# A change to a kernel

A Trainium2 kernel in raw Bass for eight cores. Each change is traced through the code before it is run; then its result is given, and at the end why.

## The inputs

From the reference program:

~~~python
kernel_name = 'mk_early_fusion_d4_tok_img1024_r4_436ead'
~~~

The reference program's inputs, by name, type and shape, before any split over the cores:

~~~text
x: float32 [4, 1, 512, 256]
txt: float32 [4, 32, 256]
L0_tok_W_qkv: float32 [256, 768]
L0_tok_b_qkv: float32 [768]
L0_tok_W_out: float32 [256, 256]
L0_tok_b_out: float32 [256]
L0_tok_ln_gamma: float32 [256]
L0_tok_ln_beta: float32 [256]
L0_attn_Wqkv: float32 [768, 256]
L0_attn_Wout: float32 [256, 256]
L0_attn_alpha: float32 [16, 8]
L0_attn_beta: float32 [16, 8]
L0_ffn_t_emb: float32 [4, 256]
L0_ffn_sw1: float32 [256, 512]
L0_ffn_sb1: float32 [512]
L0_ffn_sw3: float32 [256, 512]
L0_ffn_sb3: float32 [512]
L0_ffn_sw2: float32 [512, 256]
L0_ffn_sb2: float32 [256]
L0_ffn_w1: float32 [8, 256, 256]
L0_ffn_b1: float32 [8, 256]
L0_ffn_w2: float32 [8, 256, 256]
L0_ffn_b2: float32 [8, 256]
L1_attn_Wq: float32 [256, 256]
L1_attn_Wk: float32 [256, 256]
L1_attn_Wv: float32 [256, 256]
L1_attn_Wo: float32 [256, 256]
L1_ffn_enc_w: float32 [256, 512]
L1_ffn_enc_b: float32 [512]
L1_ffn_s2c_w: float32 [512, 64]
L1_ffn_s2c_b: float32 [64]
L1_ffn_r_w1: float32 [64, 64]
L1_ffn_r_b1: float32 [64]
L1_ffn_r_w2: float32 [64, 8]
L1_ffn_r_b2: float32 [8]
L1_ffn_e_w1: float32 [8, 64, 256]
L1_ffn_e_b1: float32 [8, 256]
L1_ffn_e_w2: float32 [8, 256, 64]
L1_ffn_e_b2: float32 [8, 64]
L1_ffn_c2s_w: float32 [64, 512]
L1_ffn_c2s_b: float32 [512]
L1_ffn_dec_w: float32 [512, 256]
L1_ffn_dec_b: float32 [256]
L1_ffn_ln_g: float32 [256]
L1_ffn_ln_b: float32 [256]
L2_attn_Wq: float32 [256, 1024]
L2_attn_Wk: float32 [256, 1024]
L2_attn_Wv: float32 [256, 1024]
L2_attn_Wr: float32 [1024, 256]
L2_ffn_ln1_g: float32 [256]
L2_ffn_ln1_b: float32 [256]
L2_ffn_Wqkv: float32 [256, 768]
L2_ffn_bqkv: float32 [768]
L2_ffn_Wo: float32 [256, 256]
L2_ffn_bo: float32 [256]
L2_ffn_ln2_g: float32 [256]
L2_ffn_ln2_b: float32 [256]
L2_ffn_gate_w: float32 [256, 8]
L2_ffn_W1: float32 [8, 256, 1024]
L2_ffn_b1: float32 [8, 1024]
L2_ffn_W2: float32 [8, 1024, 256]
L2_ffn_b2: float32 [8, 256]
L2_ffn_rW1: float32 [256, 1024]
L2_ffn_rb1: float32 [1024]
L2_ffn_rW2: float32 [1024, 256]
L2_ffn_rb2: float32 [256]
L2_ffn_coef_w: float32 [256, 2]
L2_ffn_coef_b: float32 [2]
L3_attn_ln_g: float32 [256]
L3_attn_ln_b: float32 [256]
L3_attn_w_qkv: float32 [768, 256]
L3_attn_b_qkv: float32 [768]
L3_attn_w_ent: float32 [1, 256]
L3_attn_b_ent: float32 [1]
L3_attn_w_out: float32 [256, 256]
L3_attn_b_out: float32 [256]
L3_ffn_w12: float32 [8, 1024, 256]
L3_ffn_w3: float32 [8, 256, 512]
L3_ffn_gate_w: float32 [8, 256]
~~~

## The kernel

This version passes the check below. Parts that the changes do not touch are left out, as marked.

~~~python
import concourse.bass as bass
from concourse import mybir
from collections import namedtuple
from contextlib import ExitStack, contextmanager
from itertools import takewhile
F32 = mybir.dt.float32
BF16 = mybir.dt.bfloat16
F32R = mybir.dt.float32r
ALU = mybir.AluOpType
ACT = mybir.ActivationFunctionType
AX = mybir.AxisListType
P = 128
# ... lines 13 to 15 left out
T = S_IMG + S_TXT
# ... lines 17 to 24 left out
E = 8
BANK = 512
VW = 32
PART_ROWS = 96
MAX_ROW = 96
MAX_PARTS = 2
RING = 6
# ... lines 32 to 61 left out
    at, out = 0, {}
# ... lines 63 to 91 left out
def stage(nc, env, label):
    block, new_sem = env["layer"]
    with ExitStack() as scope:
        def sb(name, shape, dt):
            return scope.enter_context(nc.sbuf_tensor(f"{label}_{name}", shape, dt))
# ... lines 97 to 106 left out
def layer_norm(nc, env, label, src, dst, n, eps, gamma=None, beta=None, add_to=None,
# ... lines 108 to 110 left out
    pieces = [(0, half), (half, n)]
    square, log, rstd, rstd2 = env["square"], env["log"], env["rstd"], env["rstd2"]
    with stage(nc, env, label) as (block, sb, sem):
# ... lines 114 to 137 left out
        def _(pe):
            def projection(i, mc):
                a, b = pieces[i]
# ... lines 141 to 143 left out
            def mean(i):
                a, b = pieces[i]
# ... lines 146 to 151 left out
            def variance(i):
                a, b = pieces[i]
# ... lines 154 to 185 left out
        def _(act):
            act.preload_act_table_set("natural_log_exp_and_others")
            for i, (a, b) in enumerate(pieces):
# ... lines 189 to 208 left out
        def _(dve):
            chain = Chain(dve, step)
            def add(i, mc):
                a, b = pieces[i]
# ... lines 213 to 225 left out
            for i, (a, b) in enumerate(pieces):
# ... lines 227 to 234 left out
            for i, (a, b) in enumerate(pieces):
# ... lines 236 to 262 left out
            if again and dst is not dst2:
                a, b = pieces[1]
# ... lines 265 to 267 left out
        if again and dst is not dst2:
            @block.gpsimd
            def _(pool):
                a, b = pieces[0]
# ... lines 272 to 289 left out
def attention_order(wide, poly, bias, heads, nch, nqch, parts, in_prob, in_smax):
# ... lines 291 to 293 left out
    def maxima(g, h):
        return [] if poly else [("smax", g, h + 1 - in_smax[t], t) for t in range(nqch) if (h + 1) % in_smax[t] == 0]
    def ahead(g):
        out = stacks(g, 0) + stacks(g, 1) + maxima(g, 0) + stacks(g, 2) + maxima(g, 1) + stacks(g, 3)
        return out + (maxima(g, 2) + [("mrow", g, 0)] + maxima(g, 3) if not poly else [])
    def sums(g, t, part):
        last = t == nch - 1 and part == parts[t] - 1
        return [("av", g, t, part)] + ([("ocopy", g)] if last else [])
# ... lines 302 to 306 left out
        before, due = None, []
# ... lines 308 to 331 left out
    else:
        sides = "kqb" if bias else "kq"
        steps += [("dense", side, 0) for side in sides]
        first = ahead(0)
        two = 2 * len(stacks(0, 0))
        steps += [("value", t, 0) for t in range(2)] + first[:two]
        steps += mixed(first[two:], [("value", t, 0) for t in range(2, nch)] +
                       ([] if bias else [("dense", side, 1) for side in sides]))
        deferred = [] if poly else [("mrow", 0, 2)]
        waiting, due, since, to_norm = [], [], 0, []
        for g in range(groups):
            probs = [("prob", g, t, h) for t in range(nch) for h in range(0, heads, in_prob[t])]
# ... lines 344 to 347 left out
            for s in main:
# ... lines 349 to 358 left out
                if t == 0 and h == 1:
                    steps += deferred
                    deferred = [] if poly else [("mrow", g + 1, 2)]
                since += 1
                if waiting and since >= 2 and (t < nch - 1 or g + 1 == groups or nqch > 4 and not poly):
# ... lines 364 to 366 left out
                if h + in_prob[t] == heads:
# ... lines 368 to 379 left out
def attention(nc, env, label, x, n, wqkv, out, causal=False, poly=False, bias=False, wide=False,
# ... lines 381 to 390 left out
    mrows = P if bias else PART_ROWS
# ... lines 392 to 394 left out
    toks, qtoks = windows(n), windows(m)
    nch, nqch = len(toks), len(qtoks)
    hard = causal and not wide
    kind16 = "own" if own else "soft" if wide else "hard"
# ... lines 399 to 408 left out
    def key_end(t):
        return min(P * (t + 1) * n // m, n) if hard else n
    def q_start(t):
        return P * t * m // n if hard else 0
    in_prob = [max(k for k in ((1, 2, 4) if hard else (1,)) if k == 1 or k * (m - q_start(t)) <= BANK)
               for t in range(nch)]
    in_smax = [2 if hard and 2 * key_end(t) <= BANK else 1 for t in range(nqch)]
    steps = attention_order(wide, poly, bias, heads, nch, nqch, [len(q_pieces(t)) for t in range(nch)],
                            in_prob, in_smax)
    block_uses = [heads // k for k in in_prob]
    def probs_of(block_no, h=0):
        g, t = divmod(block_no, nch)
        return g * sum(block_uses) + sum(block_uses[:t]) + -(-h // in_prob[t])
    def columns_of(step):
# ... lines 423 to 425 left out
        if kind == "smax":
            return in_smax[step[3]] * key_end(step[3])
        if kind == "prob":
            return in_prob[step[2]] * (m - q_start(step[2]))
        return {"value": BANK, "mrow": BANK * min(heads, 2), "norm": m, "project": 2 * KC * BANK}[kind]
    place, held_by, ring_at, fills = {}, [None] * RING, 0, [0] * RING
    for step in steps:
# ... lines 433 to 436 left out
        first = ring_at if ring_at + count <= RING else 0
        fills[first] += 1
        before = {held_by[k] for k in range(first, first + count)} - {None}
        place[step[-1]] = first, count, fills[first], sorted(before)
        held_by[first:first + count] = [step[-1]] * count
        ring_at = (first + count) % RING
    def pieces_of(use, a, b):
        first, count, _, _ = place[use]
        w = (b - a) // count
        return [(first + i, a + i * w, a + i * w + w) for i in range(count)]
    def over(use, lo, hi, total):
        first, count, _, _ = place[use]
        return ps[lo:hi, first:first + count, 0:total // count]
# ... lines 450 to 455 left out
    with stage(nc, env, label) as (block, sb, sem):
# ... lines 457 to 459 left out
        k_bufs = groups if paired else 2
        kst = [sb(f"kst{i}", [P, pairs if paired else heads, n], F32R) for i in range(k_bufs)]
        qst = [sb(f"qst{i}", [P, heads, m], F32R) for i in range(2)]
        kst2 = [sb(f"kst2_{i}", [P, heads, n], F32R) for i in range(2)] if wide else kst
        qst2 = [sb(f"qst2_{i}", [P, heads, m], F32R) for i in range(2)] if wide else qst
# ... lines 465 to 497 left out
        def q_by_act(g):
            return g == 0 and not wide and not poly
        def stack_of(h):
            return h // 2 if paired else h
# ... lines 502 to 511 left out
        def mask_parts(pieces, window, stretch):
            start, lo = window
            zero, first, end = (int(k * stretch) for k in (start, start + lo, start + P))
            return [(bank, a, max(a, first), min(b, end), zero) for bank, a, b in pieces if max(a, first) < min(b, end)]
# ... lines 516 to 529 left out
        def _(pe):
# ... lines 531 to 539 left out
            def from_tokens(step, pieces):
                side, use = step[1], step[-1]
                for bank, a, b in pieces:
# ... lines 543 to 547 left out
                    off = (first_key if side == "k" else 0) + ((step[2] * heads + step[3]) * hd if wide else step[2] * P)
                    for c in range(KC):
                        mm = pe.matmul(ps[:, bank, 0:b - a], wqkv[:, c, off:off + P], tokens_of(side, c, a, b),
                                       start=(c == 0), stop=(c == KC - 1))
                return mm
            of_tokens = [(step, pieces_of(step[-1], 0, across(step[1]))) for step in leading]
            for step, pieces in of_tokens:
                if step[1] == "b":
                    from_tokens(step, pieces).then_inc(ready(step[-1])[0], 1)
            for loaded in weights_loaded:
                pe.wait_ge(loaded.sem, loaded.whole)
            if x_ready:
                pe.wait_ge(x_ready.sem, x_ready.half)
            for step, pieces in of_tokens:
                if step[1] != "b" and len(pieces) == 2:
                    from_tokens(step, pieces[:1])
            if x_ready:
                pe.wait_ge(x_ready.sem, x_ready.whole)
            for step, pieces in of_tokens:
                if step[1] != "b":
                    from_tokens(step, pieces[-1:]).then_inc(ready(step[-1])[0], 1)
            first_av = next(k for k, step in enumerate(steps) if step[0] == "av")
            idled = False
            for no, step in enumerate(steps):
                kind, use = step[0], step[-1]
                if no < len(leading):
                    continue
                if kind not in UNPLACED:
                    for earlier in place[use][3]:
                        if no < first_av and not bias and kind_of[earlier][0] == "dense":
                            if x_ready and x_ready.banks and not idled:
                                pe.wait_ge(*x_ready.banks)
                            idled = True
                            keep_busy(pe, env, RING, 6 if nth[earlier] == KC else 3)
                        pe.wait_ge(last_reader[kind_of[earlier]], nth[earlier])
                if kind == "project":
                    project(range(step[1]))
                elif kind == "project_more":
                    project(range(step[1], groups - 1))
                elif kind == "dense":
                    from_tokens(step, pieces_of(use, 0, across(step[1]))).then_inc(ready(use)[0], 1)
                elif kind == "value":
                    _, t, w, _ = step
                    a = toks[t][0]
                    width = 512 if wide else D + (1 if gate else 0)
                    off = 2 * NH * HD2 + w * BANK if wide else 2 * D
                    for c in range(KC):
                        mm = pe.matmul(ps[:, place[use][0], 0:width], x[:, c, a:a + P],
                                       wqkv[:, c, off:off + width], start=(c == 0), stop=(c == KC - 1))
                    mm.then_inc(ready(use)[0], 1)
                elif kind == "stack":
                    _, side, g, h, _ = step
                    head = g * heads + h
                    if not wide and head % 8 == 0:
                        pe.wait_ge(low_ready[side], head // 8 + 1)
                        if bias and side == "q":
                            pe.wait_ge(low_ready["b"], head // 8 + 1)
                    if wide:
                        from_tokens(step, pieces_of(use, 0, across(side))).then_inc(ready(use)[0], 1)
                        continue
                    for bank, a, b in pieces_of(use, 0, across(side)):
                        chain = [(side, 0, high), (side, 1, low)]
                        if bias and side == "q":
                            chain += [("b", 0, high), ("b", 1, low)]
                        for j, (s, no, part) in enumerate(chain):
                            pick = env["pick_parts"]("p" if paired else s, no, head % 8)
                            mm = pe.matmul(ps[0:pick.shape[1], bank, 0:b - a], pick,
                                           part[s][:, head // 8, a:b], start=(j == 0), stop=(j == len(chain) - 1),
                                           skip_group_check=True)
                    mm.then_inc(ready(use)[0], 1)
                elif kind == "smax":
                    _, g, h0, t, _ = step
                    a = qtoks[t][0]
                    if t in (0, in_smax.index(1)):
                        h = h0 + in_smax[t] - 1
                        pe.wait_ge(*k_ready(g, h))
                        pe.wait_ge(q_stacked, g + 1 if wide else g * heads + h + 1)
                        if g < (1 if paired else 2) and h0 == 0:
                            if wide:
                                pe.wait_ge(fixes_loaded[g], 32)
# ... lines 628 to 645 stand in the diff
                    _, g, h, _ = step
                    pe.wait_ge(mparts_ready, g * pairs + h // 2 + 1)
                    for i in range(min(heads, 2)):
                        out16 = ps[:, place[use][0] + i, :].bitcast(BF16)
                        for t, (a, lo) in enumerate(qtoks):
                            mm = pe.transpose(out16[MAX_ROW:MAX_ROW + MAX_PARTS, a + lo:a + P],
                                              mparts[g % 2][lo:P, t, h + i, :], c16("ident")[lo:P, lo:P])
                    mm.then_inc(ready(use)[0], 1)
                elif kind == "prob":
                    _, g, t, h0, _ = step
                    a = toks[t][0]
                    if t == 0:
                        if poly:
                            pe.wait_ge(*k_ready(g, h0))
                            pe.wait_ge(q_stacked, g * heads + h0 + 1)
                        else:
# ... lines 662 to 679 stand in the diff
                    _, g, t, part = step
                    lo = toks[t][1]
                    block_no = g * nch + t
                    if part == 0:
                        if block_no == 0:
                            pe.wait_ge(values_ready if gate else values_read, nch * (2 if wide else 1))
                        pe.wait_ge(masked if poly else exps_ready, probs_of(block_no + 1))
                        earlier = g - (2 if cut == m else 1)
                        if t == 0 and earlier >= 0:
                            pe.wait_ge(sums_copied, earlier + 1)
                    start, stop = t == 0, t == nch - 1
                    i, u, v = q_pieces(t)[part]
                    o = u - (cut if i else 0)
                    for h in range(heads):
                        mm = pe.matmul(ps[sum_rows * h:sum_rows * h + sum_rows, sum_bank(g, i), o:o + v - u],
                                       value[lo:P, t, g * heads + h, :],
                                       prob[lo:P, (block_no % prob_bufs) * heads + h, u:v], start=start, stop=stop,
                                       skip_group_check=True)
                    if part == len(q_pieces(t)) - 1:
                        mm.then_inc(probs_used, 1)
                elif kind == "norm":
                    _, g, _ = step
                    pe.wait_ge(sums_copied, g + 1)
                    if wide:
                        pe.wait_ge(summed, (g + 1) * (nch - 1) * heads)
                    for bank, a, b in pieces_of(use, 0, m):
                        if wide:
                            for h in range(heads):
                                mm = pe.matmul(ps[HD2 * h:HD2 * h + HD2, bank, 0:b - a], c32("mean")[:, 0:HD2],
                                               ksum[:, g % 2, h, a:b], start=True, stop=True, skip_group_check=True)
                            continue
                        mm = pe.matmul(ps[:, bank, 0:b - a], c32("sum_rows"),
                                       osum[:, g % 2, a:b], start=True, stop=True)
                    mm.then_inc(ready(use)[0], 1)
        @block.scalar
        def _(act):
            for step in steps:
                kind, use = step[0], step[-1]
                if kind == "dense":
                    _, side, mc, _ = step
                    act.wait_ge(*ready(use))
                    b = vec({"q": bq, "k": bk, "b": "zero"}[side], mc)
                    act.activation(cut_up(use, high[side][:, mc, :]), over(use, 0, P, across(side)), ACT.Identity, bias=b)\
                        .then_inc(high_ready[side], 1)
                elif kind == "value" and values_by_act:
                    _, t, w, _ = step
                    lo = toks[t][1]
                    act.wait_ge(*ready(use))
                    if not wide:
                        act.wait_ge(set_up, 1)
                    per = BANK // HD2 if wide else NH
                    act.activation(value[lo:P, t, w * per:w * per + per, 0:hd],
                                   ps[lo:P, place[use][0], 0:per * hd].rearrange("p (h d) -> p h d", h=per), ACT.Copy)\
                        .then_inc(values_read, 1)
                elif kind == "value" and gate:
                    _, t, w, _ = step
                    lo = toks[t][1]
                    act.wait_ge(*ready(use))
                    act.activation(gates[lo:P, t:t + 1], ps[lo:P, place[use][0], D:D + 1], ACT.Sigmoid,
                                   bias=row(gate)[lo:P, :]).then_inc(gate_ready, 1)
                elif kind == "stack":
                    _, side, g, h, _ = step
                    if wide:
                        act.wait_ge(*ready(use))
                        b = g % 2
                        dst = kst if side == "k" else qst
                        for i in range(heads):
                            lo = HD2 * i
                            a = act.activation(cut_up(use, dst[b][lo:lo + HD2, i, :]), over(use, lo, lo + HD2, n),
                                               ACT.Copy)
                        a.then_inc(k_high if side == "k" else q_high, 1)
                    elif side == "q" and q_by_act(g):
                        rows = P if bias else PART_ROWS
                        act.wait_ge(*ready(use))
                        act.activation(cut_up(use, qst[0][0:rows, h, :]), over(use, 0, rows, m), ACT.Copy)\
                            .then_inc(q_stacked, 1)
                    elif side == "k":
                        act.wait_ge(*ready(use))
                        rows = HD2 if bias else PART_ROWS
                        act.activation(cut_up(use, kst[g % 2][0:rows, h, :]), over(use, 0, rows, n), ACT.Copy)\
                            .then_inc(k_stacked, 1)
                elif kind == "prob":
                    _, g, t, h, _ = step
                    lo = toks[t][1]
# ... lines 764 to 773 left out
                    func = ACT.Square if poly else ACT.Exp
                    args = {"scale": exp_scale}
                    if poly:
                        args = {"bias": vec("root_half")[lo:P], "scale": exp_scale * 0.5 ** 0.5}
                    a, b = q_start(t), m
                    k = in_prob[t]
# ... lines 780 to 802 left out
                elif kind == "mrow":
# ... lines 804 to 808 left out
                    act.activation(qst2[g % 2][MAX_ROW:MAX_ROW + MAX_PARTS, h:h + k, :],
                                   src[MAX_ROW:MAX_ROW + MAX_PARTS, :, 0:m], ACT.Copy).then_inc(mrows_ready, 1)
                elif kind == "norm":
# ... lines 812 to 815 left out
                    act.activation(cut_up(use, inv[:, :]), over(use, 0, P, m), ACT.Ln,
                                   bias=vec("eps6" if poly else "zero"), scale=float(D) * 2 ** 20 if wide else 1.0)\
# ... lines 818 to 822 left out
        def _(pool):
            chain = Chain(pool, pool_step)
            if wide:
                for i in range(2):
                    fix_k, fix_q = fixes
                    pool.dma_start(kst2[i][HD2:MAX_ROW + MAX_PARTS, :, :], fix_k).then_inc(fixes_loaded[i], 16)
                    pool.dma_start(qst2[i][HD2:MAX_ROW, :, :], fix_q).then_inc(fixes_loaded[i], 16)
# ... lines 830 to 840 left out
            for i in range(2):
# ... lines 842 to 845 left out
                elif not wide and not poly and i == 0:
# ... lines 847 to 850 left out
            for g in range(1, groups if paired else 0):
                if not poly:
# ... lines 853 to 864 left out
            for step in steps:
                kind = step[0]
                if kind == "prob" and wide and step[2]:
                    _, g, t, h, _ = step
                    lo = toks[t][1]
# ... lines 870 to 884 left out
        def _(dve):
# ... lines 886 to 891 left out
            for no, step in enumerate(steps):
# ... lines 893 to 904 left out
                elif kind == "value" and not values_by_act:
                    _, t, w, _ = step
                    lo = toks[t][1]
# ... lines 908 to 919 left out
                elif kind == "stack" and wide:
# ... lines 921 to 923 left out
                    for i in range(heads):
                        lo, other = HD2 * i, HD2 * (1 - i)
                        src = over(use, lo, lo + HD2, n)
                        if side == "k":
                            high_part, low_part = kst[b][lo:lo + HD2, i, :], kst2[b][0:HD2, i, :]
# ... lines 929 to 933 left out
                    for i in range(heads):
# ... lines 935 to 937 left out
                        else:
                            v = dve.tensor_copy(qst2[b][0:HD2, i, :], qst[b][lo:lo + HD2, i, :])
# ... lines 940 to 949 left out
                elif kind == "smax":
                    _, g, h, t, _ = step
                    lo = qtoks[t][1]
                    b = key_end(t)
                    dve.wait_ge(*ready(use))
                    k = in_smax[t]
# ... lines 956 to 968 left out
                elif kind == "prob" and poly:
                    _, g, t, h, _ = step
                    a, lo = toks[t]
                    block_no = g * nch + t
                    dve.wait_ge(exps_ready, probs_of(block_no, h + 1))
                    at, k = (block_no % prob_bufs) * heads + h, in_prob[t]
                    of_heads = prob[lo:P, at:at + k, :]
                    later, here = of_heads[:, :, a + P:n], of_heads[:, :, a + lo:a + P]
# ... lines 977 to 982 left out
def hash_ffn(nc, env, label, x, h, w, x_ready, loaded):
# ... lines 984 to 987 left out
    pieces = [(0, half), (half, n)]
# ... lines 989 to 997 left out
    with stage(nc, env, label) as (block, sb, sem):
# ... lines 999 to 1016 left out
        def _(pe):
            def gate_or_up(use, i):
                kind, k = steps[use]
                m = w["f0_sw1"] if kind == "a" else w["f0_sw3"]
                a, b = pieces[i]
# ... lines 1022 to 1030 left out
            for use, (kind, k) in enumerate(steps):
# ... lines 1032 to 1037 left out
                elif kind == "c":
                    pe.wait_ge(gated_ready, fc)
                    for i, (a, b) in enumerate(pieces):
# ... lines 1041 to 1155 left out
def moe(nc, env, label, x, xrows, route_x, route_rows, route_b, w1, w2, hidden_chunks, outw, func,
# ... lines 1157 to 1160 left out
    toks = chunks(n)
    nt, full = len(toks), n // P
# ... lines 1163 to 1184 left out
    with stage(nc, env, label) as (block, sb, sem):
        logits = sb("logits", [P, nt, E], F32)
        names = ("left", "chosen", "first", "key", "weight", "pick1")
        left, chosen, first, key, weight, pick1 = [sb(k, [P, nt, E], F32) for k in names]
# ... lines 1189 to 1238 left out
        def _(pe):
# ... lines 1240 to 1255 left out
            for use, (kind, e, f) in enumerate(steps):
# ... lines 1257 to 1259 left out
                if kind == "logit":
                    pe.wait_ge(inputs_loaded.sem, inputs_loaded.whole)
                    pe.wait_ge(x_ready.sem, x_ready.whole)
                    for t, (a, rows) in enumerate(toks):
# ... lines 1264 to 1267 left out
                elif kind == "turn":
                    keep_busy(pe, env, ni * s, 4)
                    pe.wait_ge(comb_ready, 1)
                    for t, (a, rows) in enumerate(toks):
# ... lines 1272 to 1356 left out
        def _(dve):
# ... lines 1358 to 1403 left out
            a, rows = toks[-1]
# ... lines 1405 to 1425 left out
            take_first(first[:, :, :])
            chain(dve.tensor_tensor(pick1[:, :, :], pick1[:, :, :], first[:, :, :], ALU.add))
# ... lines 1428 to 1445 left out
def top1_experts(nc, env, label, x, h, res, buffers, experts_up, experts_down, x_ready):
    ps, vec, c32, c16, row = env["ps"], env["vec"], env["c"], env["c16"], env["row"]
    w_route, w1, w2, table = buffers
    toks = chunks(T)
    nt = len(toks)
# ... lines 1451 to 1460 left out
    with stage(nc, env, label) as (block, sb, sem):
# ... lines 1462 to 1502 left out
        def x_banks(part):
            out = []
            for t in range(0, nt, 2):
                rows, k = toks[t][1], min(2, nt - t)
# ... lines 1507 to 1544 left out
        def _(pe):
# ... lines 1546 to 1554 left out
            for t, (a, rows) in enumerate(toks):
# ... lines 1556 to 1559 left out
            for t, (a, rows) in enumerate(toks):
# ... lines 1561 to 1568 left out
            for t in range(nt):
                for u in range(t + 1):
                    rows = toks[u][1]
# ... lines 1572 to 1574 left out
            for u in range(nt):
                rows = toks[u][1]
# ... lines 1577 to 1583 left out
            for t, (a, rows) in enumerate(toks):
# ... lines 1585 to 1605 left out
            for g in range(spans):
                pe.wait_ge(slots_ready, nt * (g + 1))
                for mc in range(KC):
# ... lines 1609 to 1611 left out
                    for t, (a, rows) in enumerate(toks):
# ... lines 1613 to 1617 left out
            def first(j):
# ... lines 1619 to 1654 left out
            for j in range(BLOCKS + 2):
                if j < BLOCKS:
                    first(j)
# ... lines 1658 to 1709 left out
        def _(dve):
# ... lines 1711 to 1720 left out
            tail = toks[-1][1]
# ... lines 1722 to 1767 left out
            for g in range(spans):
                if g >= 2:
                    dve.wait_ge(span_gathered, KC * (g - 1))
                for t, (a, rows) in enumerate(toks):
# ... lines 1772 to 1800 left out
def build(nc, a):
# ... lines 1802 to 1805 left out
    with ExitStack() as scope:
        def sb(name, shape, dt=F32):
            return scope.enter_context(nc.sbuf_tensor(name, shape, dt))
# ... lines 1809 to 1882 left out
        with layer(nc, env), ExitStack() as scope2:
            ready = layer_norm(nc, env, "ln_a1", h, xa, T, "eps5")
            project = small_attention("a1", xa, T, causal=True, poly=True, exp_scale=HD ** -0.5,
                                      prefetch=weights("a2"), x_ready=ready)
            def sb2(name, shape):
                return scope2.enter_context(nc.sbuf_tensor(name, shape, F32))
# ... lines 1889 to 1909 left out
        def expert_inputs(stack, label, width, n):
            route = stack.enter_context(nc.sbuf_tensor(f"{label}_route_sb", [P, KC, n], F32))
            first = stack.enter_context(nc.sbuf_tensor(f"{label}_w1_sb", [P, 2, KC, width], F32))
            sources = a[f"{label}_route"], a[f"{label}_w1"][0]
            return (route, first), [(dst, src.rearrange("(c p) n -> p c n", p=P))
                                    for dst, src in zip((route[:, :, :], first[:, 0, :, :]), sources)]
        with layer(nc, env):
# ... lines 1917 to 1930 left out
            with f2_scope:
                def sb3(name, shape):
                    return f2_scope.enter_context(nc.sbuf_tensor(name, shape, F32))
# ... lines 1934 to 2022 left out
    for at, part in TRIG_PARTS:
# ... lines 2024 to 2038 left out
        for at, part in order:
# ... lines 2040 to 2044 left out
        at, at2 = places_of(P, side), places_of(2 * P, side)
# ... lines 2046 to 2054 left out
        at, places = places_of(P, side), places_of(T, side)
# ... lines 2056 to 2127 left out
~~~

## The check

Each version is built for the chip and then run in the instruction-level simulator with its race detector on. The run must end, and the outputs must be finite and agree with the reference within bounds. A version can fail by a data race, a semaphore race, a deadlock, NaN or inf, wrong values, a read of memory that it has not written, or a refusal by the build. The simulator fills memory that was never written with NaN and refuses most reads of bytes that still belong to an earlier tile. The race detector takes semaphore waits and drains, with what follows from them, as order. Queue order serves between TensorE's matmuls and transposes, except in the row-tile case below; on another engine it does not order a compute instruction's write after an earlier compute instruction's read, whatever the distance. It also counts as data races, when nothing orders them, two engines on one PSUM bank and 32-partition quadrant, reads included; two matmuls from different row tiles of one tiling mode into one bank and quadrant; and two Pool instructions in which different Q7 cores both read or both write the same 16 partitions, the cores being counted from each operand's start partition. A wait on an engine's compute instruction covers its earlier compute instructions. Most reads of SBUF or PSUM bytes last written under another tensor's name are refused, padding included.

## Change 1, to the kernel above

~~~diff
--- before.py
+++ after.py
@@ -628,18 +628,19 @@
                             else:
                                 pe.wait_ge(set_up, g + 2)
                     last = key_end(t)
-                    for h in range(h0, h0 + in_smax[t]):
-                        at = 0 if in_smax[t] == 1 else (h - h0) * last
-                        pieces = pieces_of(use, 0, last)
-                        to_mask = mask_parts(pieces, qtoks[t], n / m) if hard else []
+                    pieces = pieces_of(use, 0, last)
+                    to_mask = mask_parts(pieces, qtoks[t], n / m) if hard else []
+                    of_heads = [(h, 0 if in_smax[t] == 1 else (h - h0) * last) for h in range(h0, h0 + in_smax[t])]
+                    for h, at in of_heads:
                         for bank, u, v in pieces:
                             if wide:
                                 pe.matmul(ps[:, bank, 0:v - u], qst[g % 2][:, h, a:a + P], kst[g % 2][:, h, u:v],
                                           start=True, stop=False, skip_group_check=True)
                             mm = pe.matmul(ps[:, bank, at:at + v - u], qst2[g % 2][0:mrows, h, a:a + P],
-                                           kst2[g % k_bufs][0:mrows, stack_of(h), u:v], start=not wide,
+                                           kst2[g % k_bufs][0:mrows, stack_of(h), u:v], start=not wide and h == h0,
                                            stop=not to_mask, skip_group_check=True)
-                        if to_mask:
+                    if to_mask:
+                        for h, at in of_heads:
                             mm = mask_into(pe, to_mask, mask_q, at)
                     mm.then_inc(ready(use)[0], 1)
                 elif kind == "mrow":
@@ -662,18 +663,20 @@
                             pe.wait_ge(mrows_ready, g * pairs + h0 // 2 + 1)
                     k = PART_ROWS if poly else krows
                     first = q_start(t)
-                    for h in range(h0, h0 + in_prob[t]):
-                        at = 0 if in_prob[t] == 1 else (h - h0) * (m - first)
-                        pieces = pieces_of(use, first, m)
-                        to_mask = mask_parts(pieces, toks[t], m / n) if (hard and not poly) or wide else []
+                    pieces = pieces_of(use, first, m)
+                    to_mask = mask_parts(pieces, toks[t], m / n) if (hard and not poly) or wide else []
+                    of_heads = [(h, 0 if in_prob[t] == 1 else (h - h0) * (m - first))
+                                for h in range(h0, h0 + in_prob[t])]
+                    for h, at in of_heads:
                         for bank, u, v in pieces:
                             if wide:
                                 pe.matmul(ps[:, bank, 0:v - u], kst[g % 2][:, h, a:a + P], qst[g % 2][:, h, u:v],
                                           start=True, stop=False, skip_group_check=True)
                             mm = pe.matmul(ps[:, bank, at:at + v - u], kst2[g % k_bufs][0:k, stack_of(h), a:a + P],
-                                           qst2[g % 2][0:k, h, u:v], start=not wide, stop=not to_mask,
+                                           qst2[g % 2][0:k, h, u:v], start=not wide and h == h0, stop=not to_mask,
                                            skip_group_check=True)
-                        if to_mask:
+                    if to_mask:
+                        for h, at in of_heads:
                             mm = mask_into(pe, to_mask, mask_k, at)
                     mm.then_inc(ready(use)[0], 1)
                 elif kind == "av":
~~~

### Trace

**Step 1: the hunks.**
- Hunk 1, `smax` branch on the PE queue: `pieces` and `to_mask` move out of the head loop. A list `of_heads` of `(h, at)` is formed. The score matmul's flag becomes `start=not wide and h == h0`. All `mask_into` calls move into a second loop after all score matmuls. It touches the ring bank of `use`, `qst2`, `kst2`, `mask_q` and the increment on `ready(use)`.
- Hunk 2, `prob` branch: the same three edits, with `first`, `m`, `mask_k` and `in_prob[t]`. It touches the ring bank of `use`, `kst2`, `qst2` and `ready(use)`.
- No semaphore, buffer, shape or wait is added or removed.

**Step 2: the hoisted names.** Do `pieces` and `to_mask` depend on `h`? They are `pieces_of(use, 0, last)` and `mask_parts(pieces, qtoks[t], n / m)`, with `last = key_end(t)`. None of these has `h` in it. Hunk 2 uses `use, first, m` and `toks[t], m / n`, again without `h`. Both functions return lists (`return [(first + i, ...)`, `return [(bank, a, ...)`), so walking `to_mask` a second time finds the same entries rather than a spent generator. The comprehension's `h` is local to it, and the later loop binds `h` and `at` afresh. `k` in hunk 2 is set before the loops and no comprehension there rebinds it. The `of_heads` in the vector function belongs to a different function. Names close.

**Step 3: how many banks a multi-head step has.** The new flag gives `start` only at `h0`, so every bank that a later head writes must already have been cleared by `h0`. Could a later head write a bank that `h0` did not? For `smax`, `in_smax = [2 if hard and 2 * key_end(t) <= BANK else 1 ...]`. Two heads therefore occupy at most 512 fp32 columns. `columns_of` returns `in_smax[step[3]] * key_end(step[3])`, the same quantity. For `prob`, k above 1 needs `k * (m - q_start(t)) <= BANK`, and `columns_of` returns that product. The lines that turn columns into `count` are left out (433 to 436), but at most 512 columns fit one bank. Moreover, both heads walk the same `pieces`, so whatever banks `h0` visits are exactly those the later heads visit. Each bank gets a start from `h0`.

**Step 4: written bits, two heads in `smax`.** Take `in_smax[t] = 2` with `last = 128` as a sample width. `of_heads` is `[(h0, 0), (h0+1, 128)]`.
- Head `h0`: `start=True`, columns 0 to 127 of `ps[:, bank, ...]`. The stationary operand `qst2[...][0:mrows, h, a:a + P]` has 128 columns, so all four quadrants are covered. The Trainium skill's PSUM page says a `first_mm` matmul clears the bits of the whole 2 KiB bank over the quadrants it writes; its own columns are then set.
- Head `h0+1`: `start=False`, columns 128 to 255. Those bits were just cleared, so the matmul overwrites and sets them. Stale data from the bank's previous user does not enter the sum.
- Mask for `h0`, at 0: its bits are still set, since the second head no longer clears the bank, so it adds.
- Mask for `h0+1`, at 128: bits set, so it adds.

The question was whether deferring the masks loses the first head's partial sum. It would if the second head kept `start=True`: the clear would make mask 0 overwrite. The added `h == h0` is exactly what prevents that. This is the page's idiom of one `first_mm` per bank and quadrant with disjoint columns.

**Step 5: disjoint columns.** Head widths are `v - u = last` for a single piece, and the stride is `(h - h0) * last`. Nothing overlaps. In `prob` with k = 4 and width w, offsets are 0, w, 2w, 3w and the last ends at 4w ≤ 512. The middle trip, `h0+2`, writes 2w to 3w on cleared bits. The poly form has `to_mask` empty when not wide, so `stop=not to_mask` is true for every head and no mask loop runs. Later heads overwrite cleared columns in the same way.

**Step 6: single-head and wide steps.** With `in_smax[t] = 1` the loop runs once, `h == h0` is true, `at` is 0, and the flag is `not wide`, as before. This includes two-bank pieces: each bank receives its own start. With `wide`, `hard` is false, so both counts are 1; the preceding high-part matmul has `start=True` and the second stays without start. The mask follows directly. The emitted stream is the one it was.

**Step 7: can something get between the start and the later heads?** All these instructions are on the PE queue, back to back, with no other PE write between them. The tensor-engine page says matmuls start and complete in program order, so the clear precedes the second head's write. Could a different group share the ring bank? The waits `pe.wait_ge(last_reader[kind_of[earlier]], nth[earlier])` precede the step, and the ring hands the bank to one step at a time. The open interval holds no foreign bits.

**Step 8: the completion increment.** `mm.then_inc(ready(use)[0], 1)` must sit on the last writer. With masks, `mm` is rebound by the last `mask_into`, now the last head's mask, which is still the last matmul issued. Without masks it is the last score matmul. One increment per step remains, so the counts of the vector and scalar readers hold. A reader cannot see the bank before all heads have been masked.

**Step 9: operand readiness.** The second head's score matmul now comes before the first mask. Was a wait relied on in between? No wait stands inside either loop, before or after. The `smax` waits name the last head: `h = h0 + in_smax[t] - 1`, then `k_ready(g, h)` and `q_stacked`. The `set_up` wait of the `smax` branch stands ahead of the loop too. Some wait lines in the `prob` branch lie outside the diff's context, but none falls between the heads.

**Step 10: mask_into and row tiles.** Its body is left out. It is called with the same `to_mask`, mask and `at` values per head. If it itself set start, the old mask would have erased the scores of its own head, so it accumulates. A score contraction of 96 or 128 rows needs the full row span, and score and mask matmuls already alternated in this bank; new neighbours are score-score and mask-mask, each pair of one shape. `skip_group_check=True` stands on the visible matmuls, so two open groups meet no refusal there.

**Step 11: weighing.** No fault was found. The riskiest new access is the second head's `start=False` write into stale PSUM columns; it closes on `start=not wide and h == h0` of the first head in the same bank, with `2 * key_end(t) <= BANK` keeping both in one bank. What remains uncertain is the unseen `mask_into`. The forecast is that this version passes.

Verdict before the run: it passes the check (chance of passing: 94 in 100).

### Result

The version passed the check. It also gave the right result on a Trainium2 chip.

## Why change 1 passed

A near version produced NaN or inf:

~~~text
NonfiniteError: dt.float32@banks_set+512:[[4096, 128], [1, 272]]_acted has 3191 nonfinite elements, 9.165326286764707%
~~~

From that version to this one:

~~~diff
--- before.py
+++ after.py
@@ -638,5 +638,5 @@
                                           start=True, stop=False, skip_group_check=True)
                             mm = pe.matmul(ps[:, bank, at:at + v - u], qst2[g % 2][0:mrows, h, a:a + P],
-                                           kst2[g % k_bufs][0:mrows, stack_of(h), u:v], start=not wide,
+                                           kst2[g % k_bufs][0:mrows, stack_of(h), u:v], start=not wide and h == h0,
                                            stop=not to_mask, skip_group_check=True)
                     if to_mask:
@@ -674,5 +674,5 @@
                                           start=True, stop=False, skip_group_check=True)
                             mm = pe.matmul(ps[:, bank, at:at + v - u], kst2[g % k_bufs][0:k, stack_of(h), a:a + P],
-                                           qst2[g % 2][0:k, h, u:v], start=not wide, stop=not to_mask,
+                                           qst2[g % 2][0:k, h, u:v], start=not wide and h == h0, stop=not to_mask,
                                            skip_group_check=True)
                     if to_mask:
~~~

The weak place is the moved mask. In a two-head step the queue now runs score `h0`, score `h0+1`, mask `h0`, mask `h0+1`, all in one bank, since several heads are taken only where `2 * key_end(t) <= BANK` or `k * (m - q_start(t)) <= BANK`.

The rule comes from the Trainium skill's page "PSUM — Partial Sum Buffer": a `first_mm` matmul clears the written bits of the whole 2 KiB bank in its quadrants, not only of its own columns. The line that keeps this right is `start=not wide and h == h0`. Only the first score clears; later heads find clear bits in disjoint columns and overwrite, and each mask finds set bits and adds.

The near version kept `start=not wide`. Its second score clears the first head's bits, so the first head's later mask replaces scores with bare mask values. In `smax` that likely makes the row maximum wrong, and `Exp` or a later activation overflows. The message fits: 3191 of 128 × 272 = 34816 elements, 9.165%, in an `_acted` result read from PSUM at column 512. It does not name the step.

The kernel before the change also used `start=not wide` for every head, but masked each head before the next head's start, so the cleared bits were no longer needed.

The trace in hindsight. Step 4 decided it: it named the erased bits and predicted the near version's fault, a mask that would "overwrite" if the second head "kept `start=True`". Step 3 supplied the single bank.

Step 10 is unsupported for `prob` in "A score contraction of 96 or 128 rows": that holds for `smax`, where `mrows = P if bias else PART_ROWS`. In `prob` the rows are `PART_ROWS if poly else krows`, and the value of `krows` is not printed.

Step 10 also rested on the left-out body of `mask_into`. The pass, with the near version's failure, supports that it accumulates. Step 3 rested partly on the left-out count lines, but its point that all heads walk the same `pieces` stands without them. The chip run was right too.

To carry over. When accumulating matmuls of several groups in one PSUM bank and quadrant are reordered, check that no group's start falls between another group's start and its last addition; on trn2 a start clears the written bits of the whole bank in its quadrants.
